# A change to a kernel

A Trainium2 kernel in raw Bass. Each change is traced through the code before it is run; then its result is given, and at the end why.

## The inputs

From the reference program:

~~~python
kernel_name = 'mk_seq_preln_d2_jaxref_r8_5fc204'
~~~

The reference program's inputs, by name, type and shape:

~~~text
L0_attn_x: float32 [16, 512, 128]
L0_attn_in_proj_w: bfloat16 [512, 128]
L0_attn_out_proj_w: bfloat16 [128, 256]
L0_attn_conv_w: bfloat16 [256, 1, 4]
L0_attn_conv_b: bfloat16 [256]
L0_attn_dt_proj_w: bfloat16 [256, 64]
L0_attn_dt_proj_b: bfloat16 [256]
L0_attn_x_proj_w: bfloat16 [96, 256]
L0_attn_A_log: bfloat16 [256, 16]
L0_attn_D_skip: bfloat16 [256]
L0_ffn_Wg: float32 [128, 8]
L0_ffn_bg: float32 [8]
L0_ffn_W1: float32 [8, 128, 128]
L0_ffn_b1: float32 [8, 128]
L0_ffn_W2: float32 [8, 128, 128]
L0_ffn_b2: float32 [8, 128]
L1_attn_gamma: float32 [128]
L1_attn_w_qkv: float32 [128, 3072]
L1_attn_w_out: float32 [1024, 128]
L1_ffn_Wr: float32 [48, 128]
L1_ffn_W1: float32 [48, 4, 128, 128]
L1_ffn_b1: float32 [48, 4, 128]
L1_ffn_W2: float32 [48, 4, 128, 32]
L1_ffn_b2: float32 [48, 4, 32]
~~~

## The kernel

This version passes the check below. Parts that the changes do not touch are left out, as marked.

~~~python
from contextlib import ExitStack
import numpy as np
import concourse.bass as bass
from concourse import mybir
F32 = mybir.dt.float32
F32R = mybir.dt.float32r
BF16 = mybir.dt.bfloat16
I32 = mybir.dt.int32
U32 = mybir.dt.uint32
I16 = mybir.dt.int16
U16 = mybir.dt.uint16
ALU = mybir.AluOpType
ACT = mybir.ActivationFunctionType
AX = mybir.AxisListType
P = 128
SEQ = 512
BATCH = 16
TPB = SEQ // P
NTILE = BATCH * TPB
TOKENS = BATCH * SEQ
EPS = 1e-5
TAPS = 4
NST = 16
# ... lines 24 to 32 left out
SEG = 4
# ... lines 34 to 36 left out
def constants(nc, ctx, prefix, specs, cst):
    tiles = {name: ctx.enter_context(nc.sbuf_tensor(prefix + name, shape, dt)) for name, shape, dt, _ in specs}
    loads = [(tiles[name][tuple([slice(None)] * len(shape))], cst[key]) for name, shape, dt, key in specs]
    return tiles, loads
ATTENTION_CONSTANTS = (
    ("w_q", [P, HEADS * DH], F32, "w_q"), ("w_k", [P, HEADS * DH], F32, "w_k"), ("w_v", [P, HEADS * DH], F32, "w_v"),
    ("w_o", [P, HEADS * DH // P, P], F32, "w_o"), ("gamma", [P, 1], F32, "gamma"), ("w_r", [P, NE1], F32, "w_r"),
    ("ident", [P, P], F32, "ident_f"))
CHOICE_CONSTANTS = (
    ("ident", [P, P], F32, "ident_f"),
# ... lines 47 to 55 left out
    ("b1", [P, NE1, SEG], F32, "e_b1"),
    ("b2", [P, NE1], F32, "e_b2"))
def mamba_and_experts(nc, c, cst, x_all, decay_home, hc_home, NB):
    x_dram = c["x"].rearrange("(t p) d -> p t d", p=P)
    with ExitStack() as ctx:
        def sb(name, shape, dt):
            return ctx.enter_context(nc.sbuf_tensor("a_" + name, shape, dt))
        def pb(name, shape, dt=F32):
            return ctx.enter_context(nc.psum_tensor("a_" + name, shape, dt))
        def sem(name):
            return ctx.enter_context(nc.semaphore("a_" + name))
        w_in = sb("w_in", [P, 4, P], BF16)
        w_out = sb("w_out", [P, 2, P], BF16)
        w_xp = sb("w_xp", [P, 2, P], BF16)
        w_dt = sb("w_dt", [P, 2, P], BF16)
        conv_w = sb("conv_w", [P, 2, TAPS], BF16)
        conv_b = sb("conv_b", [P, 2], BF16)
        dt_b = sb("dt_b", [P, 2], BF16)
        skip = sb("skip", [P, 2], BF16)
        a_log = sb("a_log", [P, 2, NST], BF16)
        pick_b = sb("pick_b", [P, NST, P], BF16)
        pick_e = sb("pick_e", [P, NE0, P], BF16)
        ident_b = sb("ident_b", [P, P], BF16)
        ident_f = sb("ident_f", [P, P], F32)
        w_gate = sb("w_gate", [P, NE0], F32)
        b_gate = sb("b_gate", [P, NE0], F32)
        w1 = sb("w1", [P, NE0, P], F32)
        b1 = sb("b1", [P, NE0], F32)
        w2 = sb("w2", [P, NE0, P], F32)
        b2 = sb("b2", [P, P], F32)
        rank8 = sb("rank8", [P, NE0], F32)
        scal = sb("scal", [P, 2 * TAPS + 6], F32)
        a_neg = sb("a_neg", [P, 2, NST], F32)
        a_exp = sb("a_exp", [P, 2, NST], F32)
# ... lines 90 to 95 stand in the diff
        mix_stats = sb("mix_stats", [P, TPB, 6], F32)
        mix_moments = sb("mix_moments", [P, TPB, 2], F32)
        mix_rstd = sb("mix_rstd", [P, TPB], F32)
        var_eps = sb("var_eps", [P, TPB], F32)
        centred = sb("centred", [P, TPB, P], F32)
        xn = sb("xn", [P, TPB, P], BF16)
        xn_t = sb("xn_t", [P, SEQ], BF16)
        x_pad = sb("x_pad", [P, 2, TAPS - 1 + SEQ], BF16)
# ... lines 104 to 112 left out
        dt_raw = sb("dt_raw", [P, 2, SEQ], BF16)
        dt_v = sb("dt_v", [P, 2, SEQ], BF16)
        ex = sb("ex", [P, 2, SEQ], F32)
        ln1 = sb("ln1", [P, 2, SEQ], F32)
        ser = sb("ser", [P, 2, SEQ], F32)
        lp = sb("lp", [P, 2, SEQ], BF16)
        delta = sb("delta", [P, 2, 2, SEQ], BF16)
        du = sb("du", [P, 2, 2, SEQ], F32)
# ... lines 121 to 141 left out
        turn_bf = wide[:, 0, :].bitcast(BF16)
        up_bank = (wide[:, 0, :], s_ps[:, :])
        mixture = wide[:, 1, :]
        gate_in, gate_logit, gate_top, gate_rank, gate_one = (
# ... lines 146 to 151 stand in the diff
        sp_go = sem("sp_go")
        v_const = sem("v_const")
        norm_stats = sem("norm_stats")
        norm_sums = sem("norm_sums")
        norm_root = sem("norm_root")
        normed = sem("normed")
# ... lines 158 to 166 left out
        c_stored = sem("c_stored")
        c_loaded = tuple(sem("c_loaded%d" % k) for k in range(4))
        dted = sem("dted")
# ... lines 170 to 175 stand in the diff
        du_done = sem("du_done")
        b_made = sem("b_made")
        drove = sem("drove")
# ... lines 179 to 198 left out
        chose_t = sem("chose_t")
        choice_out = sem("choice_out")
        upped = sem("upped")
# ... lines 202 to 217 stand in the diff
                engine.wait_ge(semaphore, count)
        def wide_row(t):
            return t.unsqueeze(2).to_broadcast([P, TPB, P])
        def tiles(n):
            return x_all[:, bass.ds(n * TPB, TPB), :]
# ... lines 223 to 230 stand in the diff
                sp.wait_ge(proj_out, s + 1)
                sp.sem_inc(sp_go, 1)
                wait(sp, c_loaded[3], 16 * s)
                sp.sem_inc(sp_go, 1)
                sp.dma_start(bc_rows, proj[RANK + NST:RANK + 2 * NST, par, :]).then_inc(c_stored, 16)
                sp.wait_ge(c_stored, 16 * (s + 1))
                sp.sem_inc(sp_go, 1)
                for k in range(4):
                    wait(sp, hc_made, (s - 1) * NST + (k + 1) * CH)
                    sp.sem_inc(sp_go, 1)
                    sp.dma_start(c_row[:, k * CH:(k + 1) * CH, :],
                                 bc_rows[k * CH:(k + 1) * CH, :].partition_broadcast(P)).then_inc(c_loaded[k], 16)
            c_rows(0, 0)
            for dst, src in c["later"][0]:
                sp.dma_start(dst, src).then_inc(c["later"][1], 16)
            c_rows(1, 1)
            with sp.Fori(2, NB, 2) as s:
# ... lines 248 to 250 left out
        def _(pool):
            pool.memset(m_half[:, :], -0.5).then_inc(prepared, 1)
            pool.memset(eps_t[:, :], EPS).then_inc(prepared, 1)
# ... lines 254 to 260 stand in the diff
                pool.wait_ge(norm_root, 3 * s + 1)
                pool.tensor_tensor(rstd[:, :], var_eps[:, :], m_half[:, :], ALU.pow).then_inc(norm_root, 1)
                pool.tensor_tensor(centred[:, :, :], tiles(s), wide_row(moments[:, :, 0]),
                                   ALU.subtract).then_inc(norm_root, 1)
                pool.wait_ge(norm_root, 3 * s + 3)
# ... lines 266 to 276 stand in the diff
                pool.wait_ge(delta_done, s + 1)
                pool.wait_ge(u_done, s + 1)
                wait(pool, drove, (s - 1) * NST)
                pool.tensor_tensor(du[:, par, :, :], delta[:, par, :, :], u[:, :, :], ALU.mult).then_inc(du_done, 1)
            def gate(s):
                pool.wait_ge(sig_done, 2 * s + 2)
                wait(pool, yg_done, s)
                pool.tensor_tensor(gz[:, :, :], z[:, :, :], sig_z[:, :, :], ALU.mult).then_inc(gz_done, 1)
            def hcs(s, n):
# ... lines 286 to 289 left out
                pool.tensor_tensor(hc[:, n % 2, :, :], h[:, n % 4, :, :],
                                   c_row[:, n, :].unsqueeze(1).to_broadcast([P, 2, SEQ]),
                                   ALU.mult).then_inc(hc_made, 1)
            def gated(m):
# ... lines 294 to 296 left out
                pool.tensor_tensor(yg[:, :, :], yt[:, :, :], gz[:, :, :], ALU.mult).then_inc(yg_done, 1)
            def residual(m):
                pool.wait_ge(mix_out, m + 1)
                pool.tensor_tensor(tiles(m), tiles(m), mix[:, :, :], ALU.add).then_inc(x1_done, 1)
            def mix_normalise(m):
                pool.wait_ge(mix_sums, m + 1)
                pool.tensor_tensor(var_eps[:, :], mix_moments[:, :, 1], eps_t[:, :], ALU.add).then_inc(mix_root, 1)
                pool.wait_ge(mix_root, 3 * m + 1)
                pool.tensor_tensor(mix_rstd[:, :], var_eps[:, :], m_half[:, :], ALU.pow).then_inc(mix_root, 1)
                pool.tensor_tensor(centred[:, :, :], tiles(m), wide_row(mix_moments[:, :, 0]),
                                   ALU.subtract).then_inc(mix_root, 1)
                pool.wait_ge(mix_root, 3 * m + 3)
                wait(pool, xf_flipped, m)
                pool.tensor_tensor(xf[:, :, :], centred[:, :, :], wide_row(mix_rstd[:, :]),
                                   ALU.mult).then_inc(mix_normed, 1)
            def sequence(i, par, prep, post):
                for n in range(NST):
# ... lines 314 to 317 left out
                    if n == 1 and prep:
                        normalise(i + 1)
# ... lines 320 to 324 left out
                    if n == 4 and post:
                        mix_normalise(i - 1)
                    if prep:
# ... lines 328 to 337 stand in the diff
                sequence(i, 0, True, True)
                sequence(i + 1, 1, True, True)
            sequence(NB - 2, 0, True, True)
            sequence(NB - 1, 1, False, True)
            hcs(NB - 1, NST - 1)
            gated(NB - 1)
            residual(NB - 1)
# ... lines 345 to 351 stand in the diff
            def norm_flip(s):
                act.wait_ge(flipped, s + 1)
                act.activation(xn_t[:, :], turn_bf[:, 0:SEQ], ACT.Copy).then_inc(flip_out, 1)
            def x_copy(s):
                act.wait_ge(in_made, 3 * s + 1)
                act.activation(x_pad[:, :, TAPS - 1:], wide[:, :, :], ACT.Copy).then_inc(in_out, 1)
# ... lines 358 to 360 left out
            def conv_bias(s):
                act.wait_ge(in_out, 3 * s + 2)
                wait(act, u_done, s)
                for k in range(2):
                    ins = act.activation(xc[:, k, :], conv[:, k, :], ACT.Identity, bias=scal[:, 8 + k:9 + k])
# ... lines 366 to 370 left out
            def sigmoid_x(s):
                act.wait_ge(xc_done, s + 1)
                wait(act, u_done, s)
                act.activation(sig_x[:, :, :], xc[:, :, :], ACT.Sigmoid).then_inc(sig_done, 1)
            def sigmoid_z(s):
                act.wait_ge(in_out, 3 * s + 3)
                act.activation(sig_z[:, :, :], z[:, :, :], ACT.Sigmoid).then_inc(sig_done, 1)
# ... lines 378 to 382 left out
            def dt_copy(s):
                act.wait_ge(dted, s + 1)
                wait(act, delta_done, s)
                act.activation(dt_raw[:, :, :], wide[:, :, :], ACT.Copy).then_inc(dt_out, 1)
            def dt_bias(s):
                act.wait_ge(dt_out, s + 1)
                for k in range(2):
                    ins = act.activation(dt_v[:, k, :], dt_raw[:, k, :], ACT.Identity, bias=scal[:, 10 + k:11 + k])
                ins.then_inc(dt_v_done, 1)
            def soft_exp(s):
# ... lines 393 to 407 stand in the diff
                if n == 0:
                    act.wait_ge(delta_done, s + 1)
                wait(act, scanned, s * NST + n - 3)
                act.activation(decay[:, n % 4, 0, :], delta[:, par, 0, :], ACT.Exp, scale=a_neg[:, 0, n:n + 1])
                act.activation(decay[:, n % 4, 1, 1:], delta[:, par, 1, 1:], ACT.Exp,
                               scale=a_neg[:, 1, n:n + 1]).then_inc(decayed, 1)
# ... lines 414 to 417 left out
            def skip_part(s):
                act.wait_ge(u_done, s + 1)
                wait(act, yt_done, s)
                for k in range(2):
                    ins = act.activation(ud[:, k, :], u[:, k, :], ACT.Copy, scale=scal[:, 12 + k:13 + k])
# ... lines 423 to 436 left out
            def gelus(m, *experts):
                for e in experts:
                    act.wait_ge(upped, m * NE0 + e + 1)
                    wait(act, downed, m * NE0 + e - 1)
                    act.activation(act_h[:, e % 2, :], up_bank[e % 2], ACT.Gelu, bias=b1[:, e:e + 1]).then_inc(gelued, 1)
            def sequence(i, par, prep, post, tail):
                for n in range(NST):
# ... lines 444 to 468 left out
                    if prep:
                        norm_flip(i + 1) if n == 2 else None
                        conv_bias(i + 1) if n == 4 else None
                        dt_bias(i + 1) if n == 8 else None
# ... lines 473 to 481 stand in the diff
            conv_bias(0)
            z_copy(0)
# ... lines 484 to 494 stand in the diff
            sequence(1, 1, True, True, False)
            with nc.Fori(2, NB - 2, 2, engines=(mybir.EngineType.Activation,), hint_back_edge=True) as i:
                sequence(i, 0, True, True, True)
# ... lines 498 to 502 left out
            mix_copy(NB - 1)
            xf_copy(NB - 1)
            choice_copies(NB - 1)
# ... lines 506 to 522 stand in the diff
                for t in range(TPB):
                    ins = dve.bn_stats(stats[:, t, :], tiles(s)[:, t, :])
                ins.then_inc(norm_stats, 1)
                dve.wait_ge(norm_stats, s + 1)
                dve.sem_inc(v_go, 1)
                for t in range(TPB):
                    ins = dve.bn_aggr(moments[:, t, :], stats[:, t, :])
                ins.then_inc(norm_sums, 1)
            def silu(s):
                dve.wait_ge(sig_done, 2 * s + 1)
                wait(dve, ud_done, s)
                wait(dve, du_done, s)
# ... lines 535 to 541 stand in the diff
                dve.wait_ge(y_out, m + 1)
                dve.wait_ge(ud_done, m + 1)
                wait(dve, yg_done, m)
                dve.tensor_tensor(yt[:, :, :], yb[:, :, :], ud[:, :, :], ALU.add).then_inc(yt_done, 1)
# ... lines 546 to 557 left out
            def choose(m):
# ... lines 559 to 563 left out
                dve.tensor_tensor(gate_logit, gate_in, per_expert(b_gate[:, :]), ALU.add).then_inc(choosing, 1)
# ... lines 565 to 569 left out
                dve.tensor_tensor(gate_rank, gate_top, per_expert(rank8[:, :]), ALU.mult).then_inc(choosing, 1)
# ... lines 571 to 576 left out
                dve.tensor_scalar(choice[:, :, MASK_ROW:MASK_ROW + NE0], gate_one, -1.0, SHUT,
                                  ALU.add, ALU.mult).then_inc(chosen, 1)
            def add_mixture(m):
                dve.wait_ge(downed, (m + 1) * NE0)
                dve.tensor_tensor(tiles(m), tiles(m), mixture.rearrange("p (t d) -> p t d", d=P),
                                  ALU.add).then_inc(x2_done, 1)
            def drives(s, n, par):
                if n == 0:
                    dve.wait_ge(du_done, s + 1)
                wait(dve, scanned, s * NST + n)
                dve.wait_ge(b_made, s * NST + n + 1)
                dve.tensor_tensor(drive[:, :, :], du[:, par, :, :], b_ps[:, :].unsqueeze(1).to_broadcast([P, 2, SEQ]),
                                  ALU.mult).then_inc(drove, 1)
            def scan(s, n):
# ... lines 591 to 593 left out
                dve.tensor_tensor_scan(h[:, n % 4, :, :].rearrange("p a b -> p (a b)"),
                                       decay[:, n % 4, :, :].rearrange("p a b -> p (a b)"),
                                       drive[:, :, :].rearrange("p a b -> p (a b)"),
                                       0.0, ALU.mult, ALU.add).then_inc(scanned, 1)
            def sequence(i, par, prep, post, tail):
                for n in range(NST):
# ... lines 600 to 605 left out
                    log_part(i + 1) if n == 12 and prep else None
                    scan(i, n)
                    if n == 0 and prep:
                        if isinstance(i, int) and i == 0:
# ... lines 610 to 618 stand in the diff
                sequence(i, 0, True, True, True)
                sequence(i + 1, 1, True, True, True)
            sequence(NB - 2, 0, True, True, True)
            sequence(NB - 1, 1, False, True, True)
            add_mixture(NB - 2)
            with_skip(NB - 1)
            mix_stat(NB - 1)
            choose(NB - 1)
# ... lines 627 to 635 stand in the diff
                for t in range(TPB):
                    ins = pe.transpose(turn_bf[:, t * P:(t + 1) * P], xn[:, t, :], ident_b[:, :])
                ins.then_inc(flipped, 1)
            def x_half(s):
                pe.wait_ge(flip_out, s + 1)
                wait(pe, x2_done, s - 2)
                for k in range(2):
                    ins = pe.matmul(wide[:, k, :], w_in[:, k, :], xn_t[:, :], start=True, stop=True)
                ins.then_inc(in_made, 1)
            def convolve(s):
                pe.wait_ge(in_out, 3 * s + 1)
                for k in range(2):
                    for tap in range(TAPS):
                        ins = pe.matmul(wide[:, k, :], conv_d[:, k * TAPS + tap, :], x_pad[:, k, tap:tap + SEQ],
                                        start=tap == 0, stop=tap == TAPS - 1)
                ins.then_inc(in_made, 1)
            def z_half(s):
                pe.wait_ge(in_out, 3 * s + 2)
                for k in range(2):
                    ins = pe.matmul(wide[:, k, :], w_in[:, 2 + k, :], xn_t[:, :], start=True, stop=True)
                ins.then_inc(in_made, 1)
            def project(s):
                pe.wait_ge(u_done, s + 1)
                pe.wait_ge(in_out, 3 * s + 3)
                for k in range(2):
                    ins = pe.matmul(wide[:, 0, :], w_xp[:, k, :], u[:, k, :], start=k == 0, stop=k == 1)
                ins.then_inc(projed, 1)
            def dt_project(s, par):
                pe.wait_ge(proj_out, s + 1)
                for k in range(2):
                    ins = pe.matmul(wide[:, k, :], w_dt[:, k, :], proj[:, par, :], start=True, stop=True)
                ins.then_inc(dted, 1)
            def pick(s, n, par):
                pe.wait_ge(proj_out, s + 1) if n == 0 else None
                wait(pe, drove, s * NST + n)
                pe.matmul(b_ps[:, :], pick_b[:, n, :], proj[:, par, :], start=True, stop=True).then_inc(b_made, 1)
            def add_up(s, n):
# ... lines 673 to 675 left out
                for k in range(2):
                    ins = pe.matmul(y_ps[:, k, :], ident_f[:, :], hc[:, n % 2, k, :],
                                    start=n == 0, stop=n == NST - 1)
                ins.then_inc(y_added, 1)
            def mix_up(m):
                pe.wait_ge(yg_done, m + 1)
                for t in range(TPB):
                    for k in range(2):
                        ins = pe.matmul(s_ps[:, t * P:(t + 1) * P], yg[:, k, t * P:(t + 1) * P], w_out[:, k, :],
                                        start=k == 0, stop=k == 1)
                ins.then_inc(mixed, 1)
            def xf_turn(m):
                pe.wait_ge(mix_normed, m + 1)
                for t in range(TPB):
                    ins = pe.transpose(s_ps[:, t * P:(t + 1) * P], xf[:, t, :], ident_f[:, :])
                ins.then_inc(xf_flipped, 1)
            def gate_logits(m):
                pe.wait_ge(xf_out, m + 1)
                for t in range(TPB):
                    ins = pe.matmul(gate_in[:, t, :], xf_s[:, t * P:(t + 1) * P], w_gate[:, :], start=True, stop=True)
                ins.then_inc(logits_made, 1)
            def choice_turn(m):
                pe.wait_ge(chosen, m + 1)
                for t in range(TPB):
                    ins = pe.transpose(s_ps[:, t * P:(t + 1) * P], choice[:, t, :], ident_f[:, :])
                ins.then_inc(chose_t, 1)
            def biases(m, last=False):
# ... lines 703 to 705 left out
                for t in range(TPB):
                    pe.matmul(mixture[:, t * P:(t + 1) * P], choice_s[:, t * P:(t + 1) * P], b2[:, :],
                              start=t == 0, stop=False, skip_group_check=True)
            def up(m, e):
# ... lines 710 to 713 left out
                pe.matmul(up_bank[e % 2], w1[:, e, :], xf_s[:, :], start=True, stop=False)
                pe.matmul(up_bank[e % 2], pick_e[:, e, :], mask_s[:, :], start=False, stop=True).then_inc(upped, 1)
            def down(m, e):
                pe.wait_ge(gelued, m * NE0 + e + 1)
                for t in range(TPB):
                    ins = pe.matmul(mixture[:, t * P:(t + 1) * P], act_h[:, e % 2, t * P:(t + 1) * P], w2[:, e, :],
# ... lines 720 to 725 left out
            def sequence(i, par, prep, post, tail):
                for n in range(NST):
# ... lines 728 to 747 left out
                        z_half(i + 1) if n == 4 else None
                        dt_project(i + 1, 1 - par) if n == 7 else None
                    gate_logits(i - 1) if n == 5 and post else None
# ... lines 751 to 761 stand in the diff
            with nc.Fori(2, NB - 2, 2, engines=(mybir.EngineType.PE,), hint_back_edge=True) as i:
                sequence(i, 0, True, True, True)
                sequence(i + 1, 1, True, True, True)
# ... lines 765 to 775 left out
def attention(nc, c, w, loaded, x_all, keys, logits_all, run_max, NB):
    with ExitStack() as ctx:
        def sb(name, shape, dt=F32):
            return ctx.enter_context(nc.sbuf_tensor("b_" + name, shape, dt))
        def pb(name, shape, dt=F32):
            return ctx.enter_context(nc.psum_tensor("b_" + name, shape, dt))
        def sem(name):
            return ctx.enter_context(nc.semaphore("b_" + name))
        w_q, w_k, w_v, w_o, gamma, w_r, ident = (w[spec[0]] for spec in ATTENTION_CONSTANTS)
        gain = sb("gain", [P, 1])
        eps_t = sb("eps_t", [P, TPB])
        m_half = sb("m_half", [P, TPB])
        p_half = sb("p_half", [P, TPB])
        stats = sb("stats", [P, TPB, 6])
        moments = sb("moments", [P, TPB, 2])
        var_eps = sb("var_eps", [P, TPB])
        rstd = sb("rstd", [P, TPB])
# ... lines 793 to 795 left out
        xn = sb("xn", [P, TPB, P])
# ... lines 797 to 814 left out
        prepared = sem("prepared")
# ... lines 816 to 819 left out
        norm_sums = sem("norm_sums")
        norm_root = sem("norm_root")
# ... lines 822 to 826 left out
        normed = sem("normed")
# ... lines 828 to 870 left out
        def _(sp):
            for dst, src in c["last"][0]:
                sp.dma_start(dst, src).then_inc(c["last"][1], 16)
            for i in range(NB):
                sp.wait_ge(x3_done, i + 1)
                sp.dma_start(out_t[:, bass.ds(i * TPB, TPB), :],
                             x_all[:, bass.ds(i * TPB, TPB), :]).then_inc(x3_stored, 16)
                sp.wait_ge(row_normed, i + 1)
                sp.dma_start(rows_t[:, bass.ds(i * TPB, TPB), 0:P], xl[:, :, :]).then_inc(row_stored, 16)
            sp.wait_ge(x3_stored, 16 * NB)
            sp.wait_ge(row_stored, 16 * NB)
        @block.gpsimd
        def _(pool):
            pool.memset(m_half[:, :], -0.5).then_inc(prepared, 1)
            pool.memset(eps_t[:, :], EPS).then_inc(prepared, 1)
            pool.memset(p_half[:, :], 0.5).then_inc(prepared, 1)
            pool.memset(run_max[:, :], -3.0e38).then_inc(prepared, 1)
            pool.wait_ge(prepared, 4)
            def root(sums_made, root_made, n, count):
                pool.wait_ge(sums_made, n + 1)
                pool.tensor_tensor(var_eps[:, :], moments[:, :, 1], eps_t[:, :], ALU.add).then_inc(g_step, 1)
                pool.wait_ge(g_step, count)
                pool.tensor_tensor(rstd[:, :], var_eps[:, :], m_half[:, :], ALU.pow).then_inc(root_made, 1)
            def length(n):
                pool.wait_ge(sq_made, n + 1)
                pool.tensor_tensor(norm_len[:, :], sq_norm[:, :], p_half[:, :], ALU.pow).then_inc(len_made, 1)
            def even(i, g):
                pool.wait_ge(inverted, i * NU + g + 1)
                pool.sem_inc(go, 1)
                for h in range(2):
                    pool.tensor_scalar(probs[:, g % 4, h, :], probs[:, g % 4, h, :], inv[:, g % 4, h:h + 1], None,
                                       ALU.mult).then_inc(evened, 1)
            def sequence(i, first, more):
                for g in range(NU):
# ... lines 905 to 908 left out
                    if more and AT_NORM.get(g) == 1:
                        root(norm_sums, norm_root, i + 1, i * 2 + 2)
                    if more and AT_NORM.get(g) == 2:
                        length(i + 1)
            root(norm_sums, norm_root, 0, 1)
# ... lines 914 to 922 left out
        def _(act):
            act.wait_ge(loaded, 16 * len(ATTENTION_CONSTANTS))
# ... lines 925 to 929 left out
            def exps(i, g, h):
                act.wait_ge(maxed, i * NU + g + 1) if h == 0 else None
                ins = act.activation(probs[:, g % 4, h, :], s_ps[:, g % 2, h, :], ACT.Exp,
# ... lines 933 to 976 left out
        def _(dve):
            dve.wait_ge(loaded, 16 * len(ATTENTION_CONSTANTS))
            dve.wait_ge(prepared, 4)
            dve.tensor_scalar(gain[:, :], gamma[:, :], 1.0, None, ALU.add).then_inc(v_prepared, 1)
            def tiles(n):
                return x_all[:, bass.ds(n * TPB, TPB), :]
# ... lines 983 to 987 left out
            def bn_aggr(n, made, sums_made):
                dve.wait_ge(made, n + 1)
                dve.sem_inc(go, 1)
                for t in range(TPB):
                    ins = dve.bn_aggr(moments[:, t, :], stats[:, t, :])
                ins.then_inc(sums_made, 1)
            def norm_step(n, k):
                if k == 0:
                    bn_stats(n, stats_made)
                if k == 1:
                    bn_aggr(n, stats_made, norm_sums)
                if k == 2:
                    dve.wait_ge(norm_root, n + 1)
                    dve.tensor_tensor(sq_norm[:, :], moments[:, :, 1], rstd[:, :], ALU.mult).then_inc(sq_step, 1)
                    dve.wait_ge(sq_step, 2 * n + 1)
                    dve.tensor_tensor(sq_norm[:, :], sq_norm[:, :], rstd[:, :], ALU.mult).then_inc(sq_step, 1)
                    dve.wait_ge(sq_step, 2 * n + 2)
                    dve.tensor_scalar(sq_norm[:, :], sq_norm[:, :], float(P), 0.0, ALU.mult,
                                      ALU.max).then_inc(sq_made, 1)
                if k == 3:
# ... lines 1008 to 1012 left out
                    dve.scalar_tensor_tensor(xscale[:, :], xscale[:, :], float(P) ** 0.5, rstd[:, :],
                                             ALU.mult, ALU.mult).then_inc(scale_made, 1)
                if k == 4:
                    dve.wait_ge(scale_made, n + 1)
                    for t in range(TPB):
                        ins = dve.tensor_scalar(xn[:, t, :], tiles(n)[:, t, :], moments[:, t, 0:1],
                                                xscale[:, t:t + 1], ALU.subtract, ALU.mult)
                    ins.then_inc(normed, 1)
            def q_copy(n, j, first=False):
                dve.wait_ge(q_made, n * NPAIR + j + 1)
                dve.wait_ge(scored, n * NU + 4 * j - 4) if not first or j >= 2 else None
                dve.tensor_scalar(q_t[:, j % 2, :], m_ps[:, :], DH ** -0.5, None, ALU.mult).then_inc(q_out, 1)
# ... lines 1025 to 1042 left out
            def residual(i):
                dve.wait_ge(projected, i + 1)
                dve.tensor_tensor(tiles(i), tiles(i), m_ps[:, :].rearrange("p (t d) -> p t d", d=P),
                                  ALU.add).then_inc(x3_done, 1)
# ... lines 1047 to 1050 left out
            def row_norm(i):
                dve.wait_ge(row_root, i + 1)
                dve.wait_ge(row_stored, i * 16) if not isinstance(i, int) or i else None
                for t in range(TPB):
                    ins = dve.tensor_scalar(xl[:, t, 0:P], tiles(i)[:, t, :], moments[:, t, 0:1],
                                            rstd[:, t:t + 1], ALU.subtract, ALU.mult)
                ins.then_inc(row_normed, 1)
            def logit_copy(i):
# ... lines 1059 to 1061 left out
                dve.tensor_scalar(plain(i), lg, 0.0, None, ALU.add).then_inc(row_copied, 1)
# ... lines 1063 to 1143 left out
        def _(pe):
            pe.wait_ge(loaded, 16 * len(ATTENTION_CONSTANTS))
            def norm_turn(n, first=False):
                pe.wait_ge(normed, n + 1)
                if not first:
                    pe.wait_ge(v_out, n * NPAIR)
                for t in range(TPB):
                    ins = pe.transpose(m_ps[:, t * P:(t + 1) * P], xn[:, t, :], ident[:, :])
# ... lines 1152 to 1289 left out
def chosen_experts(nc, c, cst, w, loaded, keys, logits, run_max):
# ... lines 1291 to 1298 left out
    RW = 4
    SEG_OUT = P // SEG
    with ExitStack() as ctx:
        def sb(name, shape, dt=F32):
            return ctx.enter_context(nc.sbuf_tensor("c_" + name, shape, dt))
        def pb(name, shape, dt=F32):
            return ctx.enter_context(nc.psum_tensor("c_" + name, shape, dt))
        def sem(name):
            return ctx.enter_context(nc.semaphore("c_" + name))
        ident, ones, ones_b, before, fresh, code, part, tile_no, e_mask, place, b1, b2 = (
# ... lines 1309 to 1337 left out
        w1 = sb("w1", [P, RW, SEG, P])
        w2 = sb("w2", [P, RW, SEG, SEG_OUT])
# ... lines 1340 to 1371 left out
        w_in = [sem(f"w_in{k}") for k in range(RW)]
# ... lines 1373 to 1394 left out
        def _(sp):
            def weights(e):
                k = e % RW
                wait(sp, downed, e - RW + 1)
                sp.dma_start(w1[:, k, :, :], cst["e_w1"][e, :, :, :]).then_inc(w_in[k], 16)
                sp.dma_start(w2[:, k, :, :], cst["e_w2"][e, :, :, :]).then_inc(w_in[k], 16)
            sp.wait_ge(raised, 1)
            sp.dma_start(rows.rearrange("(t p) d -> p t d", p=P)[:, :, P:ROW], logits).then_inc(rows_done, 16)
# ... lines 1403 to 1405 left out
        def _(pool):
# ... lines 1407 to 1415 left out
            def add(e):
                pool.wait_ge(weighed, e + 1)
                wait(pool, added, 32 * e)
                for h in range(2):
                    pool.indirect_dma_start(
                        out=out, out_offset=bass.IndirectOffsetOnAxis(ap=slot_token[:, e, h:h + 1], axis=0),
                        in_=yw[:, e % 4, h, :], in_offset=None, compute_op=ALU.add).then_inc(added, 16)
            pool.wait_ge(top_out, 1)
            pool.tensor_tensor(logits, logits, top_row[:, :].unsqueeze(1).to_broadcast([P, NTILE, NE1]),
                               ALU.subtract).then_inc(lowered, 1)
# ... lines 1426 to 1428 left out
            for e in range(NE1):
                add(e)
# ... lines 1431 to 1434 left out
        def _(act):
# ... lines 1436 to 1443 left out
            def gelu(e, s):
                act.wait_ge(upped, SEG * e + s + 1)
                wait(act, downed, e - 1)
                act.activation(hid[:, e % 2, s, :], h_ps[:, s % 2, 0:2 * P], ACT.Gelu,
                               bias=b1[:, e, s:s + 1]).then_inc(gelued, 1)
            def y_out(e):
                act.wait_ge(downed, e + 1)
                wait(act, turned, e - 1)
                act.activation(y[:, e % 2, :], y_ps[:, 0:2 * P], ACT.Identity, bias=b2[:, e:e + 1]).then_inc(y_read, 1)
            act.wait_ge(loaded, 16 * len(CHOICE_CONSTANTS))
            act.wait_ge(lowered, 1)
            act.activation(logits, logits, ACT.Exp).then_inc(raised, 1)
# ... lines 1456 to 1474 left out
        def _(pe):
# ... lines 1476 to 1517 left out
            def up(e, s):
                n = SEG * e + s
                if s == 0:
                    pe.wait_ge(w_in[e % RW], 32 * (e // RW + 1))
                    pe.wait_ge(flip_out, e + 1)
                wait(pe, gelued, n - 1)
                pe.matmul(h_ps[:, s % 2, 0:2 * P], w1[:, e % RW, s, :], xg_t[:, e % 2, :], start=True,
                          stop=True).then_inc(upped, 1)
            def down(e):
                pe.wait_ge(gelued, SEG * e + SEG)
                wait(pe, y_read, e)
                for s in range(SEG):
                    ins = pe.matmul(y_ps[s * SEG_OUT:(s + 1) * SEG_OUT, 0:2 * P], w2[:, e % RW, s, :],
# ... lines 1531 to 1541 left out
            pe.wait_ge(loaded, 16 * len(CHOICE_CONSTANTS))
# ... lines 1543 to 1574 left out
        def _(dve):
# ... lines 1576 to 1586 left out
            def narrow(g, n):
                at, value = cut_u if n < 16 else cut_l, 2.0 ** (15 - n % 16)
                dve.wait_ge(counted[g], n + 1)
                own(dve.tensor_reduce(count[:, g, :], n_ps[:, g, 0:TILES_AT_ONCE * GE].rearrange(
                    "p (t e) -> p e t", e=GE), AX.X, ALU.add))
                own(dve.tensor_scalar(bit[:, g, :], count[:, g, :], float(CAP), value, ALU.is_ge, ALU.mult))
                own(dve.scalar_tensor_tensor(at[:, g, :], bit[:, g, :], -value / 2 if n % 16 < 15 else -1.0,
                                             at[:, g, :], ALU.add, ALU.add))
            def halve(g):
                at = across(cut_u[:, g, :], GE)
                own(dve.tensor_tensor(marks[:, g, :, :], upper[:, g, :, :], at, ALU.is_equal))
                own(dve.tensor_tensor(second[:, g, :, :], lower[:, g, :, :], marks[:, g, :, :], ALU.mult))
                own(dve.tensor_tensor(marks[:, g, :, :], upper[:, g, :, :], at, ALU.is_gt))
                own(dve.tensor_scalar(above[:, g, :, :], marks[:, g, :, :], 65535.0, None, ALU.mult))
                own(dve.tensor_tensor(second[:, g, :, :], second[:, g, :, :], above[:, g, :, :], ALU.add))
            def test(q):
# ... lines 1603 to 1609 left out
                own(dve.tensor_tensor(tests[:, 2, :, :], tests[:, 2, :, :], tests[:, 0, :, :], ALU.mult))
            def chain(q):
                by_expert = [tests[:, k, :, :].rearrange("p t e -> p e t") for k in range(4)]
                wait(dve, ranked, q)
                dve.tensor_tensor(kept[:, 1, :, :], by_expert[3], by_expert[0], ALU.mult)
                own(dve.tensor_tensor(kept[:, 0, :, :], by_expert[2], by_expert[1], ALU.add))
                for k in range(2):
                    ins = dve.tensor_tensor_scan(run[:, k, :, :].rearrange("p e t -> p (e t)"),
                                                 fresh[:, :, :].rearrange("p e t -> p (e t)"),
                                                 kept[:, k, :, :].rearrange("p e t -> p (e t)"), 0.0,
                                                 ALU.mult, ALU.add)
                ins.then_inc(chained, 1)
            def digits(q):
                dve.wait_ge(ranked, q + 1)
                own(dve.scalar_tensor_tensor(order[:, :, :, :].rearrange("p k e t -> p (k e t)"),
                                             r_ps[:, :, :, :].rearrange("p k e t -> p (k e t)"), 1.0,
                                             kept[:, :, :, :].rearrange("p k e t -> p (k e t)"), ALU.add, ALU.mult))
                own(dve.scalar_tensor_tensor(slot[:, :, :], order[:, 0, :, :].rearrange("p e t -> p t e"), -1.0,
                                             order[:, 1, :, :].rearrange("p e t -> p t e"), ALU.add, ALU.add))
# ... lines 1629 to 1649 left out
            def with_tile(hf):
                dve.tensor_tensor(coded[:, half(hf), 1, :], hot_b[:, half(hf), :, :].rearrange("p t a e -> p t (a e)"),
                                  tile_full[:, half(hf), :], ALU.mult).then_inc(tiled, 1)
            def collect(q):
                dve.wait_ge(inverted, 2 * q + 2)
                own(dve.tensor_copy(token[:, :, :], o_ps[:, 0:128].rearrange("p (b e) -> p b e", e=8)))
                own(dve.scalar_tensor_tensor(token[:, :, :], o_ps[:, 128:256].rearrange("p (b e) -> p b e", e=8),
                                             float(P), token[:, :, :], ALU.mult, ALU.add))
                wait(dve, placed, q)
                dve.tensor_tensor(spread[:, :, :, :], token[:, :, :].unsqueeze(2).to_broadcast([P, 16, 2, 8]),
                                  e_mask[:, :, :].unsqueeze(1).to_broadcast([P, 16, 2, 8]),
                                  ALU.mult).then_inc(grouped, 1)
# ... lines 1662 to 1665 left out
            def result(e):
# ... lines 1667 to 1670 left out
                for h in range(2):
                    ins = dve.tensor_scalar(yw[:, e % 4, h, :], back_ps[:, h * P:(h + 1) * P],
                                            xg[:, e % RX, h, P + e:P + e + 1], inv[:, e % 2:e % 2 + 1],
                                            ALU.mult, ALU.mult)
                ins.then_inc(weighed, 1)
            dve.wait_ge(loaded, 16 * len(CHOICE_CONSTANTS))
            dve.memset(cut_u[:, :, :], 0)
            own(dve.memset(cut_l[:, :, :], 32768))
            for n in range(32):
# ... lines 1680 to 1685 left out
                if n == 0:
                    dve.wait_ge(top_t, 1)
                    own(dve.tensor_reduce(top[:, :], m_ps[0:NE1, 0:P], AX.X, ALU.max))
                    own(dve.tensor_scalar(top_diag[:, :], ident[0:NE1, 0:NE1], top[:, 0:1], None, ALU.mult))
# ... lines 1690 to 1720 left out
def host_arrays(a):
# ... lines 1722 to 1724 left out
    pick_b = np.zeros((P, NST, P), bf)
    for n in range(NST):
        pick_b[RANK + n, n, :] = 1
    pick_e = np.zeros((P, NE0, P), bf)
    for e in range(NE0):
        pick_e[MASK_ROW + e, e, :] = 1
    w_xp = np.zeros((P, 2, P), bf)
    w_xp[:, :, :RANK + 2 * NST] = chan(a["L0_attn_x_proj_w"].T)
    w_dt = np.zeros((P, 2, P), bf)
    w_dt[:RANK] = a["L0_attn_dt_proj_w"].T.reshape(RANK, 2, P)
    b2 = np.zeros((P, P), np.float32)
    b2[:NE0] = a["L0_ffn_b2"]
    out = {
        "w_in": a["L0_attn_in_proj_w"].T.reshape(P, 4, P),
        "w_out": chan(a["L0_attn_out_proj_w"].T),
        "w_xp": w_xp, "w_dt": w_dt,
        "conv_w": chan(a["L0_attn_conv_w"].reshape(2 * P, TAPS)),
        "conv_b": chan(a["L0_attn_conv_b"]), "dt_b": chan(a["L0_attn_dt_proj_b"]),
        "skip": chan(a["L0_attn_D_skip"]), "a_log": chan(a["L0_attn_A_log"]),
        "pick_b": pick_b, "pick_e": pick_e,
        "ident_b": np.eye(P).astype(bf), "ident_f": np.eye(P, dtype=np.float32),
        "w_gate": a["L0_ffn_Wg"], "b_gate": a["L0_ffn_bg"],
        "w1": a["L0_ffn_W1"].transpose(1, 0, 2), "b1": a["L0_ffn_b1"].T,
        "w2": a["L0_ffn_W2"].transpose(1, 0, 2), "b2": b2,
        "rank8": np.tile(np.arange(NE0, 0, -1, dtype=np.float32), (P, 1)),
# ... lines 1750 to 1777 left out
def program(nc, x, out, cst):
    rows = nc.dram_tensor("token_rows", [TOKENS, ROW], F32).ap()
    with ExitStack() as ctx:
# ... lines 1781 to 1784 left out
        choice, choice_loads = constants(nc, ctx, "choice_", CHOICE_CONSTANTS, cst)
        x_all = ctx.enter_context(nc.sbuf_tensor("x_all", [P, NTILE, P], F32))
        with ExitStack() as stream_ctx:
            weights, weight_loads = constants(nc, stream_ctx, "attention_", ATTENTION_CONSTANTS, cst)
# ... lines 1789 to 1810 left out
~~~

## The check

Each version is built for the chip and then run in the instruction-level simulator with its race detector on. The run must end, and the outputs must be finite and agree with the reference within bounds. A version can fail by a data race, a semaphore race, a deadlock, NaN or inf, wrong values, a read of memory that it has not written, or a refusal by the build. The simulator fills memory that was never written with NaN and refuses most reads of bytes that still belong to an earlier tile.

## Change 1, to the kernel above

~~~diff
--- before.py
+++ after.py
@@ -90,6 +90,7 @@
         conv_d = sb("conv_d", [P, 2 * TAPS, P], BF16)
         eps_t = sb("eps_t", [P, TPB], F32)
         m_half = sb("m_half", [P, TPB], F32)
+        warm = sb("warm", [P, 1], F32)
         stats = sb("stats", [P, TPB, 6], F32)
         moments = sb("moments", [P, TPB, 2], F32)
         rstd = sb("rstd", [P, TPB], F32)
@@ -146,6 +147,9 @@
             s_ps[:, k * TPB * NE0:(k + 1) * TPB * NE0].rearrange("p (t e) -> p t e", e=NE0) for k in range(5))
         bc_rows = nc.dram_tensor("a_c_rows", [NST, SEQ], BF16).ap()
         loaded = sem("loaded")
+        x_first = sem("x_first")
+        small_loaded = sem("small_loaded")
+        early_loaded = sem("early_loaded")
         x_loaded = sem("x_loaded")
         prepared = sem("prepared")
         v_go = sem("v_go")
@@ -170,6 +174,7 @@
         dt_out = sem("dt_out")
         dt_v_done = sem("dt_v_done")
         soft_done = sem("soft_done")
+        relu_done = sem("relu_done")
         ser_done = sem("ser_done")
         lp_done = sem("lp_done")
         delta_done = sem("delta_done")
@@ -202,16 +207,15 @@
         gelued = sem("gelued")
         downed = sem("downed")
         x2_done = sem("x2_done")
-        NLOAD = 20
-        loads = [(w_in[:, :, :], cst["w_in"]), (w_out[:, :, :], cst["w_out"]), (w_xp[:, :, :], cst["w_xp"]),
-                 (w_dt[:, :, :], cst["w_dt"]), (conv_w[:, :, :], cst["conv_w"]), (conv_b[:, :], cst["conv_b"]),
-                 (dt_b[:, :], cst["dt_b"]), (skip[:, :], cst["skip"]), (a_log[:, :, :], cst["a_log"]),
-                 (pick_b[:, :, :], cst["pick_b"]), (pick_e[:, :, :], cst["pick_e"]),
-                 (ident_b[:, :], cst["ident_b"]), (ident_f[:, :], cst["ident_f"]), (w_gate[:, :], cst["w_gate"]),
-                 (b_gate[:, :], cst["b_gate"].partition_broadcast(P)), (w1[:, :, :], cst["w1"]),
-                 (b1[:, :], cst["b1"]), (w2[:, :, :], cst["w2"]), (b2[:, :], cst["b2"]),
-                 (rank8[:, :], cst["rank8"])]
-        assert len(loads) == NLOAD
+        small_loads = [(ident_b[:, :], cst["ident_b"]), (conv_w[:, :, :], cst["conv_w"]),
+                       (conv_b[:, :], cst["conv_b"]), (dt_b[:, :], cst["dt_b"]), (skip[:, :], cst["skip"]),
+                       (a_log[:, :, :], cst["a_log"])]
+        early_loads = [(w_in[:, :, :], cst["w_in"]), (w_xp[:, :, :], cst["w_xp"]), (w_dt[:, :, :], cst["w_dt"])]
+        late_loads = [(pick_b[:, :, :], cst["pick_b"]), (ident_f[:, :], cst["ident_f"]),
+                      (w_out[:, :, :], cst["w_out"]), (w_gate[:, :], cst["w_gate"]),
+                      (b_gate[:, :], cst["b_gate"].partition_broadcast(P)), (rank8[:, :], cst["rank8"]),
+                      (b2[:, :], cst["b2"]), (pick_e[:, :, :], cst["pick_e"]), (w1[:, :, :], cst["w1"]),
+                      (b1[:, :], cst["b1"]), (w2[:, :, :], cst["w2"])]
         CH = NST // 4
         def wait(engine, semaphore, count):
             if not isinstance(count, int) or count > 0:
@@ -223,8 +227,12 @@
         block = ctx.enter_context(nc.Block())
         @block.sync
         def _(sp):
-            sp.dma_start(x_all[:, 0:TPB, :], x_dram[:, 0:TPB, :]).then_inc(loaded, 16)
-            for dst, src in loads:
+            sp.dma_start(x_all[:, 0:TPB, :], x_dram[:, 0:TPB, :]).then_inc(x_first, 16)
+            for dst, src in small_loads:
+                sp.dma_start(dst, src).then_inc(small_loaded, 16)
+            for dst, src in early_loads:
+                sp.dma_start(dst, src).then_inc(early_loaded, 16)
+            for dst, src in late_loads:
                 sp.dma_start(dst, src).then_inc(loaded, 16)
             sp.dma_start(x_all[:, TPB:, :], x_dram[:, TPB:, :]).then_inc(x_loaded, 16)
             def c_rows(s, par):
@@ -254,7 +262,7 @@
             pool.memset(choice[:, :, :], 0.0).then_inc(prepared, 1)
             pool.memset(x_pad[:, :, 0:TAPS - 1], 0.0).then_inc(prepared, 1)
             pool.memset(decay[:, :, 1, 0:1], 0.0).then_inc(prepared, 1)
-            pool.wait_ge(prepared, 6)
+            pool.wait_ge(prepared, 5)
             def normalise(s):
                 pool.wait_ge(norm_sums, s + 1)
                 pool.tensor_tensor(var_eps[:, :], moments[:, :, 1], eps_t[:, :], ALU.add).then_inc(norm_root, 1)
@@ -266,11 +274,11 @@
                 wait(pool, flipped, s)
                 pool.tensor_tensor(xn[:, :, :], centred[:, :, :], wide_row(rstd[:, :]), ALU.mult).then_inc(normed, 1)
             def half_series(s):
-                pool.wait_ge(soft_done, 5 * s + 4)
+                pool.wait_ge(soft_done, 4 * s + 3)
                 pool.tensor_tensor(ser[:, :, :], ser[:, :, :], ex[:, :, :], ALU.mult).then_inc(ser_done, 1)
             def deltas(s, par):
                 pool.wait_ge(lp_done, s + 1)
-                pool.wait_ge(soft_done, 5 * s + 2)
+                pool.wait_ge(relu_done, s + 1)
                 wait(pool, decayed, (s - 1) * NST)
                 pool.tensor_tensor(delta[:, par, :, :], dt_raw[:, :, :], lp[:, :, :], ALU.add).then_inc(delta_done, 1)
             def dus(s, par):
@@ -328,10 +336,10 @@
                         half_series(i + 1) if n == 10 else None
                         deltas(i + 1, 1 - par) if n == 12 else None
                         dus(i + 1, 1 - par) if n == 13 else None
-            normalise(0)
-            half_series(0)
-            deltas(0, 0)
-            dus(0, 0)
+            pool.wait_ge(norm_sums, 1)
+            pool.tensor_tensor(var_eps[:, :], moments[:, :, 1], eps_t[:, :], ALU.add).then_inc(norm_root, 1)
+            pool.wait_ge(norm_root, 1)
+            pool.tensor_tensor(rstd[:, :], var_eps[:, :], m_half[:, :], ALU.pow).then_inc(norm_root, 2)
             sequence(0, 0, True, False)
             sequence(1, 1, True, True)
             with nc.Fori(2, NB - 2, 2, engines=(mybir.EngineType.Pool,), hint_back_edge=True) as i:
@@ -345,7 +353,7 @@
             mix_normalise(NB - 1)
         @block.scalar
         def _(act):
-            act.wait_ge(loaded, 16 * (NLOAD + 1))
+            act.wait_ge(small_loaded, 16 * len(small_loads))
             act.activation(a_exp[:, :, :], a_log[:, :, :], ACT.Exp).then_inc(prepared, 1)
             act.wait_ge(prepared, 6)
             act.wait_ge(v_const, 5 + 2 * TAPS)
@@ -393,15 +401,16 @@
                 act.wait_ge(dt_v_done, s + 1)
                 wait(act, ser_done, s)
                 act.activation(ex[:, :, :], dt_v[:, :, :], ACT.Abs).then_inc(soft_done, 1)
-                act.activation(dt_raw[:, :, :], dt_v[:, :, :], ACT.Relu).then_inc(soft_done, 1)
-                act.wait_ge(soft_done, 5 * s + 1)
+                act.wait_ge(soft_done, 4 * s + 1)
                 act.activation(ex[:, :, :], ex[:, :, :], ACT.Exp, scale=-1.0).then_inc(soft_done, 1)
+            def soft_relu(s):
+                act.activation(dt_raw[:, :, :], dt_v[:, :, :], ACT.Relu).then_inc(relu_done, 1)
             def soft_half(s):
-                act.wait_ge(soft_done, 5 * s + 3)
+                act.wait_ge(soft_done, 4 * s + 2)
                 wait(act, lp_done, s)
                 act.activation(ser[:, :, :], ex[:, :, :], ACT.Copy, scale=-0.5, bias=1.0).then_inc(soft_done, 1)
             def soft_ln(s):
-                act.wait_ge(soft_done, 5 * s + 3)
+                act.wait_ge(soft_done, 4 * s + 2)
                 wait(act, lp_done, s)
                 act.activation(ln1[:, :, :], ex[:, :, :], ACT.Ln, bias=1.0).then_inc(soft_done, 1)
             def decays(s, n, par):
@@ -473,9 +482,11 @@
                         if n == 9:
                             soft_exp(i + 1)
                             soft_half(i + 1)
+                            soft_relu(i + 1)
                     if post:
                         mix_copy(i - 1) if n == 3 else None
                         choice_copies(i - 1) if n == 7 else None
+            act.activation(warm[:, :], eps_t[:, 0:1], ACT.Sigmoid)
             norm_flip(0)
             x_copy(0)
             conv_copy(0)
@@ -484,11 +495,13 @@
             sigmoid_x(0)
             sigmoid_z(0)
             proj_copy(0, 0)
+            act.activation(warm[:, :], eps_t[:, 0:1], ACT.Exp)
             dt_copy(0)
             dt_bias(0)
             soft_exp(0)
             soft_half(0)
             soft_ln(0)
+            soft_relu(0)
             for n in range(3):
                 decays(0, n, 0)
             sequence(0, 0, True, False, False)
@@ -506,17 +519,19 @@
             gelus(NB - 1, *range(NE0))
         @block.vector
         def _(dve):
-            dve.wait_ge(loaded, 16 * (NLOAD + 1))
-            dve.wait_ge(prepared, 6)
-            dve.tensor_scalar(a_neg[:, :, :], a_exp[:, :, :], -1.0, None, ALU.mult).then_inc(v_const, 1)
-            dve.tensor_copy(scal[:, 0:8], conv_w[:, :, :].rearrange("p a b -> p (a b)")).then_inc(v_const, 1)
-            dve.tensor_copy(scal[:, 8:10], conv_b[:, :]).then_inc(v_const, 1)
-            dve.tensor_copy(scal[:, 10:12], dt_b[:, :]).then_inc(v_const, 1)
-            dve.tensor_copy(scal[:, 12:14], skip[:, :]).then_inc(v_const, 1)
-            dve.wait_ge(v_const, 5)
-            for k in range(2 * TAPS):
-                dve.tensor_scalar(conv_d[:, k, :], ident_b[:, :], scal[:, k:k + 1], None, ALU.mult).then_inc(v_const, 1)
-            dve.wait_ge(v_const, 5 + 2 * TAPS)
+            def constants_made():
+                dve.wait_ge(small_loaded, 16 * len(small_loads))
+                dve.tensor_copy(scal[:, 0:8], conv_w[:, :, :].rearrange("p a b -> p (a b)")).then_inc(v_const, 1)
+                dve.tensor_copy(scal[:, 8:10], conv_b[:, :]).then_inc(v_const, 1)
+                dve.tensor_copy(scal[:, 10:12], dt_b[:, :]).then_inc(v_const, 1)
+                dve.tensor_copy(scal[:, 12:14], skip[:, :]).then_inc(v_const, 1)
+                dve.wait_ge(v_const, 4)
+                for k in range(2 * TAPS):
+                    dve.tensor_scalar(conv_d[:, k, :], ident_b[:, :], scal[:, k:k + 1], None,
+                                      ALU.mult).then_inc(v_const, 1)
+                dve.wait_ge(prepared, 6)
+                dve.tensor_scalar(a_neg[:, :, :], a_exp[:, :, :], -1.0, None, ALU.mult).then_inc(v_const, 1)
+                dve.wait_ge(v_const, 5 + 2 * TAPS)
             def sums(s):
                 wait(dve, normed, s)
                 dve.sem_inc(v_go, 1)
@@ -535,7 +550,7 @@
                 dve.tensor_tensor(u[:, :, :], xc[:, :, :], sig_x[:, :, :], ALU.mult).then_inc(u_done, 1)
             def log_part(s):
                 dve.wait_ge(ser_done, s + 1)
-                dve.wait_ge(soft_done, 5 * s + 5)
+                dve.wait_ge(soft_done, 4 * s + 4)
                 wait(dve, delta_done, s)
                 dve.tensor_tensor(lp[:, :, :], ln1[:, :, :], ser[:, :, :], ALU.max).then_inc(lp_done, 1)
             def with_skip(m):
@@ -610,9 +625,29 @@
                             dve.wait_ge(x_loaded, 16)
                         sums(i + 1)
                     with_skip(i - 1) if n == 1 and post else None
+            def first_norm():
+                dve.wait_ge(norm_root, 2)
+                for t in range(TPB):
+                    ins = dve.tensor_scalar(xn[:, t, :], x_all[:, t, :], moments[:, t, 0:1], rstd[:, t:t + 1],
+                                            ALU.subtract, ALU.mult)
+                ins.then_inc(normed, 1)
+            def first_series():
+                dve.wait_ge(soft_done, 3)
+                dve.tensor_tensor(ser[:, :, :], ser[:, :, :], ex[:, :, :], ALU.mult).then_inc(ser_done, 1)
+            def first_delta():
+                dve.wait_ge(lp_done, 1)
+                dve.wait_ge(relu_done, 1)
+                dve.tensor_tensor(delta[:, 0, :, :], dt_raw[:, :, :], lp[:, :, :], ALU.add).then_inc(delta_done, 1)
+                dve.wait_ge(delta_done, 1)
+                dve.tensor_tensor(du[:, 0, :, :], delta[:, 0, :, :], u[:, :, :], ALU.mult).then_inc(du_done, 1)
+            dve.wait_ge(x_first, 16)
             sums(0)
+            constants_made()
+            first_norm()
             silu(0)
+            first_series()
             log_part(0)
+            first_delta()
             sequence(0, 0, True, False, False)
             sequence(1, 1, True, True, False)
             with nc.Fori(2, NB - 2, 2, engines=(mybir.EngineType.DVE,), hint_back_edge=True) as i:
@@ -627,9 +662,7 @@
             add_mixture(NB - 1)
         @block.tensor
         def _(pe):
-            pe.wait_ge(loaded, 16 * (NLOAD + 1))
-            pe.wait_ge(prepared, 6)
-            pe.wait_ge(v_const, 5 + 2 * TAPS)
+            pe.wait_ge(small_loaded, 16 * len(small_loads))
             def norm_turn(s):
                 pe.wait_ge(normed, s + 1)
                 wait(pe, dt_out, s)
@@ -751,11 +784,14 @@
                     if post and n >= 8:
                         experts(i - 1, n - 8, not prep)
             norm_turn(0)
+            pe.wait_ge(early_loaded, 16 * len(early_loads))
             x_half(0)
+            pe.wait_ge(v_const, 5 + 2 * TAPS)
             convolve(0)
             z_half(0)
             project(0)
             dt_project(0, 0)
+            pe.wait_ge(loaded, 16 * len(late_loads))
             pick(0, 0, 0)
             sequence(0, 0, True, False, False)
             sequence(1, 1, True, True, False)
~~~

### Trace

1. The hunks in order.
 - `warm`, SBUF [P, 1] F32.
 - New semaphores `x_first`, `small_loaded`, `early_loaded`, `relu_done`.
 - The 20 loads plus the first x tile split into 1 + 6 + 3 + 11 DMAs.
 - Pool: `wait_ge(prepared, 6)` becomes 5; `soft_done` goes from 5 to 4 per sequence; `deltas` waits `relu_done`; the prologue keeps only the root of sequence 0, with an increment of 2.
 - ACT: start waits `small_loaded`; `soft_relu` split out; two `warm` activations.
 - DVE: start replaced by `constants_made`; `first_norm`, `first_series`, `first_delta` added.
 - PE: start waits `small_loaded` only; `early_loaded`, `v_const`, `loaded` are waited later.

2. Are all loads kept? Small has ident_b, conv_w, conv_b, dt_b, skip, a_log (6). Early has w_in, w_xp, w_dt (3). Late has pick_b, ident_f, w_out, w_gate, b_gate, rank8, b2, pick_e, w1, b1, w2 (11). The total is 20. Each wait asks for the whole total (96, 48, 176), so completion order among the DMAs does not matter; the Trainium skill's DMA page warns only about partial totals on a shared semaphore.

3. Who uses late arrays without waiting `loaded`? DVE uses `b_gate` and `rank8` in `choose`, and ACT uses `b1` in `gelus`. `gate_in` comes from PE's `gate_logits`, and `gelus` waits `upped`; both PE instructions follow `pe.wait_ge(loaded, 16 * len(late_loads))`. Pool uses none of these arrays. `x_half(0)` follows the early wait, as do `project(0)` and `dt_project(0, 0)`. Closed by PE's queue.

4. `prepared`. Pool's increments: `m_half`, `eps_t`, `choice`, `x_pad`, `decay`, five in all. ACT adds a sixth: `act.activation(a_exp[:, :, :], a_log[:, :, :], ACT.Exp).then_inc(prepared, 1)`. ACT's line waits only `act.wait_ge(small_loaded, 16 * len(small_loads))`, which depends on DMAs from SP, not on Pool. Before the change Pool, ACT and DVE (and PE) all asked for 6, the total, so only one set of increments could satisfy them.

5. Now Pool asks for 5 of 6. Can 5 be reached in more than one way? Set one: Pool's five memsets. Set two: four memsets plus ACT's `a_exp`. Does anything order ACT's increment after Pool's fifth? ACT's `act.wait_ge(prepared, 6)` comes after its increment. DVE's wait for 6 in `constants_made` precedes `a_neg`, not ACT's increment. SP's first loads have no wait printed before them. So nothing orders the two; `prepared` reaching 5 does not identify the `decay` memset as done. The Trainium skill's GPSIMD page also says consecutive Pool instructions are no barrier between its cores.

6. Does the ambiguity harm data? Behind the wait Pool reads `eps_t` and `m_half`, the first two memsets. With ACT's increment counted, the missing one would typically be `decay`, which ACT touches only after waiting for 6. In practice a DMA takes about 2 µs and the memsets are short, so the values probably come out right. The fault is one of semaphore ordering rather than of numbers: a wait that different increments can meet.

7. `norm_root`. Sequence 0: add +1 (1), then `pow` with `.then_inc(norm_root, 2)` gives 3. DVE's `wait_ge(norm_root, 2)` is met only by the pow, jumping 1 to 3. `normalise(1)` waits 3*1+1 = 4 after its own add. The count agrees. The Trainium skill says compute semaphores increment by 1; whether the builder refuses an increment of 2 is not shown by the printed lines, so this remains a small doubt.

8. `first_norm`: reads `moments` and `rstd`. Pool's add followed `norm_sums`, so `norm_root` 2 implies DVE's `bn_aggr` completed. It reads `x_all` after `x_first`. `xn` is written and read by PE after `normed` 1. `sums(1)` waits `normed` 1 before rewriting `moments`; Pool's next pow needs `norm_sums` 2, so `rstd` is safe. Pool's later `normed` increment waits `flipped` 1, so it is ordered after DVE's.

9. `v_const`: 4 copies, then wait 4, then 8 conv_d, then `a_neg` makes 13 = 5 + 8. Only DVE increments it. `a_neg` follows the wait for `prepared` 6, so PE's wait for 13 before `convolve(0)` also covers the zeros of `x_pad`. ACT increments `prepared` before it waits `v_const`, so there is no cycle.

10. `soft_done`: Abs 1, Exp 2, half 3, Ln 4. Each consumer: Exp waits 4s+1, half and Ln 4s+2, `half_series` 4s+3, `log_part` 4s+4. For s = 1: 5, 6, 7, 8. Only ACT increments. `soft_relu` writes `dt_raw` after `soft_exp` waited `dt_v_done`, which follows both bias reads. `deltas` waits `relu_done` s+1. Closed.

11. `first_series` waits 3, multiplies `ser` by `ex`, raises `ser_done`; `log_part(0)` waits `ser_done` 1 and `soft_done` 4. `first_delta` waits `lp_done` 1 and `relu_done` 1, then its own `delta_done` 1 before `du`. `u` was written by `silu(0)`; the chain through PE's `pe.wait_ge(u_done, s + 1)` to `dt_copy` and `soft_done` orders it. Pool's first `ser_done`, `delta_done` and `du_done` increments belong to sequence 1. `soft_exp(1)` waits `ser_done` 1, and `log_part(1)` waits `delta_done` 1 before the `lp_done` that Pool's `deltas(1)` needs. `dus(1)` waits `u_done` 2, produced by `silu(1)`, which waits `du_done` 1. These handovers are ordered.

12. `warm` is written by ACT twice, never read; `eps_t` is ready after `prepared` 6. Both operands are [P, 1] F32 in SBUF, and the growth is small. Nothing waits on it.

13. Weighing. The moved pipeline closes at every handover examined. The certain defect on any ordering analysis is Pool's wait for 5 on a semaphore that ACT also raises, unordered with Pool's memsets. A check that reasons about possible increments should report it early, at the start of the kernel. A pass would need the detector to judge only the actual arrival order, where the memsets finish before the DMAs. The increment of 2 is the lesser doubt. Forecast: a semaphore race on `prepared`.

Verdict before the run: it fails with a semaphore race (chance of passing: 24 in 100).

### Result

The version failed with a semaphore race.

~~~text
SemaphoreRace: Activation (I-863) increments semaphore 107:a_prepared from 5 to 6 and is not ordered after Pool (I-197)'s wait for it >= 5, which can be met by Pool (I-191) (incremented it to 1), Pool (I-192) (incremented it to 2), Pool (I-193) (incremented it to 3), Pool (I-194) (incremented it to 4), Pool (I-195) (incremented it to 5) and also by Pool (I-191) (incremented it to 1), Pool (I-192) (incremented it to 2), Pool (I-193) (incremented it to 3), Pool (I-194) (incremented it to 4) and this update: on hardware the wait may pass after either.
~~~

## Trying a fix

Step 5 found it: Pool's `pool.wait_ge(prepared, 5)` (I-197) counts I-191 to I-195, but Activation's `a_exp` increment (I-863) can replace I-195. That increment must be ordered after Pool's fifth; waiting on ACT keeps Pool free of the loads.

~~~diff
--- before.py
+++ after.py
@@ -355,4 +355,5 @@
         def _(act):
             act.wait_ge(small_loaded, 16 * len(small_loads))
+            act.wait_ge(prepared, 5)
             act.activation(a_exp[:, :, :], a_log[:, :, :], ACT.Exp).then_inc(prepared, 1)
             act.wait_ge(prepared, 6)
~~~

ACT's sixth increment now follows all five that Pool's wait counts, so only the memsets can satisfy either wait for 5. Pool's memsets depend on nothing from ACT, so no cycle appears, and the waits for 6 keep their total. The risk is a hidden fault in the rearranged prologue, such as the `norm_root` increment of 2 or an unseen line; the printed handovers close, so passing is likely. Chance of passing: 80 in 100.

The patched version passed the check.

The run confirms that Activation's increment, now behind `act.wait_ge(prepared, 5)`, no longer races; the version was not run on a chip. The patch cures the fault and gives up only the overlap of `a_exp` with Pool's memsets; a semaphore of its own for `a_exp` would keep it. "Keeps Pool free of the loads" holds for that wait alone: `pool.wait_ge(norm_sums, 1)` still depends on `x_first` through DVE. The increment of 2 passed, but no run tested it alone.

## Why change 1 failed

An increment that a wait for at least a count did not count, and that can replace one it counted, is safe only when it is ordered after the wait or after the increments that the wait counted. The race detector's message applies that rule. Before the change every printed wait on this semaphore asked for the total of six, so no increment was left over.

Chip harm is unclear: the memset left out would probably be `decay`, which Pool's next instructions do not read, while ACT and DVE still waited for six.

The trace in hindsight. Step 5 decided it, and step 4's count of six increments holds. Step 9 is sound: `a_neg` follows the wait for the full total, so PE's wait for 13 before `convolve(0)` also covers the zeros of `x_pad`. Step 6's "probably" and step 7's doubt about the increment of 2 were guesses; the patched version keeps `.then_inc(norm_root, 2)` with DVE's `dve.wait_ge(norm_root, 2)` and passed, so the build accepts it. The chip question of step 6 stays open.

To carry over. When a wait for at least a count asks for less than the total of its semaphore's increments, list every set of increments that can reach that count and check that each outside increment that can replace a counted one is ordered after the wait or after the increments that the wait counted.
